# A change to a kernel

A Trainium2 kernel in raw Bass. Each change is traced through the code before it is run; then its result is given, and at the end why.

## The inputs

From the reference program:

~~~python
kernel_name = 'mk_macaron_d2_jaxref_r8_c2bab6'
~~~

The reference program's inputs, by name, type and shape:

~~~text
L0_attn_x: float32 [4, 1024, 128]
L0_attn_qkv_w: float32 [384, 128]
L0_attn_qkv_b: float32 [384]
L0_attn_proj_w: float32 [128, 128]
L0_attn_proj_b: float32 [128]
L0_ffn_W_r: float32 [128, 128]
L0_ffn_W_k: float32 [128, 128]
L0_ffn_W_v: float32 [128, 128]
L0_ffn_mu_r: float32 [128]
L0_ffn_mu_k: float32 [128]
L1_attn_Wq: float32 [128, 128]
L1_attn_bq: float32 [128]
L1_attn_Wk: float32 [128, 128]
L1_attn_bk: float32 [128]
L1_attn_Wv: float32 [128, 128]
L1_attn_bv: float32 [128]
L1_attn_Wo: float32 [128, 128]
L1_attn_bo: float32 [128]
L1_ffn_norm_scale: float32 [128]
L1_ffn_w_router: float32 [8, 128]
L1_ffn_w_up: float32 [8, 512, 128]
L1_ffn_w_down: float32 [8, 128, 256]
~~~

## The kernel

This version passes the check below. Parts that the changes do not touch are left out, as marked.

~~~python
from contextlib import ExitStack
import numpy as np
import concourse.bass as bass
from concourse import mybir
F32 = mybir.dt.float32
BF16 = mybir.dt.bfloat16
I32 = mybir.dt.int32
U32 = mybir.dt.uint32
ALU = mybir.AluOpType
ACT_FN = mybir.ActivationFunctionType
AX_X = mybir.AxisListType.X
P = 128
BATCH, SEQ, DIM = 4, 1024, 128
TOKENS = BATCH * SEQ
TILES = TOKENS // P
TPB = SEQ // P
BANK = 512
TPG = BANK // P
GROUPS = TILES // TPG
HEADS, HD = 16, 8
VW = HD + 1
EXPERTS, TOPK, HIDDEN = 8, 2, 256
LN_EPS, RMS_EPS = 1e-5, 1e-6
GUESS = float(0x5F3759DF)
HALVES = 2
HALF = TILES // HALVES
# ... lines 27 to 29 left out
ROUTES = HALF * EXPERTS
SLOT_TILES = HALF * TOPK + EXPERTS - 1
SLOTS = SLOT_TILES * P
UNIT = 2
UNITS = (SLOT_TILES + UNIT - 1) // UNIT
# ... lines 35 to 46 left out
PAIRS = HEADS // 2
HPG = 4
HEAD_GROUPS = HEADS // HPG
# ... lines 50 to 52 left out
PIECES = (slice(0, BANK // 2), slice(BANK // 2, BANK))
SCORE_BANKS, PV_BANK, AUX = ((0, 1), (2, 3), (4, 5)), 6, 7
SIDE_BANK = 1
A_LAG, A_PROBS = 2, 3
# ... lines 57 to 65 stand in the diff
PAD = P // HPG
PRODUCT, SAME_BANK, OTHER = "uses the tensor engine", "goes on with its bank", "uses others only"
class Kernel:
# ... lines 69 to 71 left out
        self.count, self.use, self.after, self.count_at = [0] * 8, {}, {}, {}
    def fill(self, key, bank):
        self.use[key] = (bank, self.count[bank])
# ... lines 75 to 77 left out
        self.after[stage] = list(self.count)
def attention_queries(b):
    yield OTHER, ("norm", b, 0)
    for half in range(HALVES):
        yield PRODUCT, ("xt", b, half)
    def rotate(i):
        for which in range(2):
# ... lines 85 to 92 left out
def attention_values(b):
    for half in range(HALVES):
        yield PRODUCT, ("val", b, half, 0)
        yield SAME_BANK, ("val", b, half, 1)
# ... lines 97 to 105 stand in the diff
        yield OTHER, ("stats", b, half)
def linear_prepare(g):
    yield PRODUCT, ("lxt", g)
# ... lines 109 to 127 left out
def turn_of(works, count=2):
    out, products = [], 0
    for work in sorted(works, key=lambda one: one[0][0] != SAME_BANK)[:count]:
# ... lines 131 to 141 left out
def side_mix(j):
    yield OTHER, ("mn", j)
    yield PRODUCT, ("mt", j)
    yield OTHER, ("md", j)
    yield OTHER, ("mx", j)
    yield PRODUCT, ("mk", j)
    yield PRODUCT, ("mr", j)
    yield PRODUCT, ("mv", j)
    yield OTHER, ("ms", j)
# ... lines 151 to 155 left out
def after_each_other(first, second, lag):
    first, second = list(first), list(second)
    out = first[:lag]
    first = first[lag:]
    while first or second:
        out += first[:1] + second[:1]
        first, second = first[1:], second[1:]
# ... lines 163 to 181 left out
def plan_start(k):
# ... lines 183 to 185 left out
    side = [(kind, g) for kinds in (("mn",), ("mt",), ("mk", "mr"), ("mv",), ("ms",)) for g in (2, 3) for kind in kinds]
    later = [("x_stats", g) for g in range(4, GROUPS)]
    for _, piece in attention_queries(0):
# ... lines 189 to 193 left out
    bound, shift = [piece for _, piece in attention_maxima(0)]
# ... lines 195 to 197 left out
    for piece in k.start:
        if piece[0] in MIX_BANKS:
# ... lines 200 to 204 left out
def plan_attention(k):
    k.true_after = {}
    works, k.a_plan, k.a_sums = [], [], []
    begin = {0: [list(attention_queries(1)) + list(attention_maxima(1))]}
# ... lines 209 to 211 left out
    done, next_batch = set(), 2
    for b in range(1, BATCH):
        begin.setdefault(STEPS_PER_BATCH * (b - 1) + A_LAG + 1, []).append(list(attention_values(b)))
    scatters = []
    for n in range(len(A_STEPS) + A_LAG):
        out, sums = [], None
        for work in begin.get(n, []):
            works.insert(len(works) if work[0][1][0] in ("norm", "factors", "mn") else 0, work)
# ... lines 220 to 229 stand in the diff
                mix += side_mixes(FIRST_MIXES + 2 * b, FIRST_MIXES + 2 * b + 2)
                begin.setdefault(n + 1, []).append(mix)
        if ("ms", FIRST_MIXES + HALF_GROUPS - 1) in out:
            routes = list(route_part(0, 0, HALF)) + list(route_part(0, 1, 0)) + list(route_slots(0))
            begin.setdefault(n + 1, []).append(routes)
        if ("ms", SIDE_MIXES - 3) in out:
            begin.setdefault(n + 1, []).append(list(route_part(1, 0, TPB)))
        if scatters and n % 2 == 0:
# ... lines 238 to 254 stand in the diff
        if key := bank_key(piece):
            k.banks.fill(key, AUX)
    for b in range(BATCH):
# ... lines 258 to 264 left out
    if piece[0] in MIX_BANKS:
        return (piece[0], 1, piece[1])
    if piece[0] in ("xt", "norms", "bound", "max", "div", "turn", "proj"):
        return piece
    if piece[0] in ("lxt", "lz", "lv", "lkt", "lstate", "ldiv", "lturn", "lproj", "rext", "rscore", "rcount"):
        return piece
    return None
def plan_linear(k):
    works, k.l_plan, k.l_sums = [], [], []
    first, second = k.l_more, list(linear_prepare(1))
# ... lines 275 to 283 left out
        r, at = divmod(i, HALF)
        pair = gathers[TOPK * (i - (UNITS + early) // TOPK):][:TOPK] if i >= (UNITS + early) // TOPK else []
        n = 0
        for j, piece in enumerate(pair):
# ... lines 288 to 294 left out
    routes, scatters = [], []
# ... lines 296 to 299 left out
        for piece in pieces:
# ... lines 301 to 304 left out
    for n in range(len(L_STEPS) + L_LAG):
        before, state, sums = [], None, None
# ... lines 307 to 328 left out
        if n >= L_LAG and L_STEPS[n - L_LAG][2] == HEAD_GROUPS - 1:
            sums = (n - L_LAG) // HEAD_GROUPS
            works.insert(0, list(linear_finish(sums)))
        extra = later.get(n, []) + scatters[:1]
        scatters = scatters[1:]
# ... lines 334 to 339 left out
        if ("rplace", 2) in extra:
            scatters = transfers("scat", 2)
# ... lines 342 to 346 left out
def unit_width(u):
    return min(UNIT, SLOT_TILES - u * UNIT)
def plan_loop(k, r):
    slots = [[] for _ in range(2 * (UNITS + 3))]
    for g in range(HALF_GROUPS):
# ... lines 352 to 358 stand in the diff
        for u, piece in enumerate(transfers("gath", r - 1)[:UNITS]):
            slots[2 * u].append(piece)
        for at in range(UNITS // TOPK):
# ... lines 362 to 370 left out
    scatters = []
    for n, out in enumerate(slots):
        if r == 0 or r == 2:
            out += turn_of(works, 4)
# ... lines 375 to 381 stand in the diff
                scatters = transfers("scat", r + 1)
# ... lines 383 to 391 stand in the diff
    for u in range(UNITS + 3):
        first, second = plan[u]
        if u < UNITS:
            k.banks.fill(("egt", r, u), 0)
        for piece in first:
# ... lines 397 to 401 left out
        for piece in second:
# ... lines 403 to 409 left out
    for bank in range(8):
        if k.banks.after[stage][bank]:
            E.wait_ge(k.free[bank], k.banks.after[stage][bank])
def dve_then(V, k, instruction):
    dve_need(V, k, dve_mark(k, instruction))
# ... lines 415 to 428 left out
        instruction = V.bn_stats(out=k.stats[:, t, :], in_=k.x[:, t, :])
    dve_then(V, k, instruction)
    for t in range(g * TPG, (g + 1) * TPG):
        instruction = V.bn_aggr(out=k.moments[:, t, :], in_=k.stats[:, t, :])
    k.moments_done = dve_mark(k, instruction)
def dve_inverse_root(V, k, out, var, bits, part, fix):
# ... lines 435 to 437 left out
    for step in range(3):
        dve_then(V, k, V.tensor_tensor(fix, part, out, ALU.mult))
        dve_then(V, k, V.tensor_tensor(fix, fix, out, ALU.mult))
        done = dve_mark(k, V.scalar_tensor_tensor(out, fix, 1.5, out, ALU.add, ALU.mult))
# ... lines 442 to 444 left out
def dve_norm_factors(V, k, tiles=slice(0, TILES)):
# ... lines 446 to 453 left out
        instruction = V.tensor_scalar(out[:, i, :], k.x[:, t, :], k.moments[:, t, 0:1], k.rstd[:, t:t + 1],
                                      ALU.subtract, ALU.mult)
    instruction.then_inc(ready, 1)
def pe_turn_group(T, k, key, source):
    bank, n = k.use[key]
    if n:
        T.wait_ge(k.free[bank], n)
    for i in range(TPG):
        instruction = T.transpose(k.ps[:, bank, i * P:(i + 1) * P], source(i), k.ident[:, :])
    instruction.then_inc(k.full[bank], 1)
# ... lines 464 to 466 left out
        at = slice(g * TPG, (g + 1) * TPG)
# ... lines 468 to 493 left out
    kind, g = piece[0], piece[1] if len(piece) > 1 else None
    if kind not in MIX_BANKS:
        return
    b, at = g // 2, (g % 2) * BANK
    bank, n = k.use[kind, 0, g]
# ... lines 499 to 525 left out
def dve_mix(V, k, piece):
    d = k.mix
    kind, g = piece[0], piece[1] if len(piece) > 1 else None
# ... lines 529 to 547 left out
        bank, n = k.use[kind, 0, g]
# ... lines 549 to 552 left out
        bank, n = k.use[kind, 0, g]
# ... lines 554 to 557 left out
    elif kind == "ms":
        V.wait_ge(k.mix_added, g + 1)
        dve_statistics(V, k, g)
def act_mix(A, k, piece):
    d = k.mix
    kind, g = piece[0], piece[1] if len(piece) > 1 else None
    if kind == "mt":
        b, at = g // 2, (g % 2) * BANK
        bank, n = k.use[kind, 0, g]
        A.wait_ge(k.full[bank], n + 1)
        A.activation(d.xt[:, b % 2, 1 + at:1 + at + BANK], k.ps[:, bank, :], ACT_FN.Copy).then_inc(k.free[bank], 1)
    elif kind == "mk":
        bank, n = k.use[kind, 0, g]
# ... lines 571 to 573 left out
        bank, n = k.use[kind, 0, g]
        A.wait_ge(k.full[bank], n + 1)
        A.activation(d.gate[:, g % 2, :], k.ps[:, bank, :], ACT_FN.Tanh, scale=0.5).then_inc(k.free[bank], 1)
def pool_mix(G, k, piece):
    d = k.mix
    if piece[0] == "mv":
        g = piece[1]
        bank, n = k.use["mv", 0, g]
        G.wait_ge(k.free[bank], n + 1)
# ... lines 583 to 589 stand in the diff
        kind, j = piece[0], piece[1] if len(piece) > 1 else None
        if kind not in MIX_BANKS:
            return
        key = (kind, 1, j)
        bank, n = k.use[key]
        if kind == "mt":
            T.wait_ge(k.mix_xn, FIRST_MIXES + j + 1)
# ... lines 597 to 609 left out
        elif kind == "mv":
            T.wait_ge(k.mix_act, FIRST_MIXES + j + 1)
# ... lines 612 to 616 left out
def dve_side_mix(V, k):
    d, mus = k.mix, k.const["mus"]
    def side(piece):
        kind, j = piece[0], piece[1] if len(piece) > 1 else None
        if kind == "factors":
            dve_norm_factors(V, k, slice(piece[1], piece[2]))
        if kind not in ("mn", "mt", "mx", "mk", "mv", "ms"):
            return
        at = (j % 2) * BANK
        xt = d.xt[:, j // 2 % 2, :]
        bank, n = k.use.get((kind, 1, j), (None, None))
        if kind == "mn":
            dve_normalise(V, k, side_group(j), side_areas(k, j)[0], k.mix_xn)
        elif kind == "mt":
            V.wait_ge(k.full[bank], n + 1)
            V.tensor_copy(xt[:, 1 + at:1 + at + BANK], k.ps[:, bank, :]).then_inc(k.free[bank], 1)
# ... lines 633 to 647 left out
        elif kind == "ms":
            V.wait_ge(k.mix_added, FIRST_MIXES + j + 1)
# ... lines 650 to 660 left out
def pool_side_mix(G, k):
    d = k.mix
    def side(piece):
        kind, j = piece[0], piece[1] if len(piece) > 1 else None
# ... lines 665 to 676 left out
        elif kind == "mv":
# ... lines 678 to 681 left out
            G.tensor_tensor(xg, xg, side_areas(k, j)[3], ALU.add).then_inc(k.mix_added, 1)
    return side
def pe_attention_side(T, k):
    d, w = k.attn, k.const["qk_w"]
    def side(piece):
        kind, b = piece[0], piece[1] if len(piece) > 1 else None
        if kind == "xt":
            T.wait_ge(k.a_xn, HALVES * b + piece[2] + 1)
            pe_turn_group(T, k, piece, lambda i: d.xn[:, i, :])
        elif kind == "rot":
            _, _, i, which, part = piece
# ... lines 693 to 704 left out
        elif kind == "norms":
# ... lines 706 to 709 left out
            T.wait_ge(k.a_square, 4 * b + i + 1)
            T.matmul(k.ps[:, bank, :], k.same_head[:, :], d.square[:, i % 2, :], start=True,
                     stop=True).then_inc(k.full[bank], 1)
        elif kind == "val":
            _, _, half, part = piece
# ... lines 715 to 726 left out
        elif kind == "bound":
            bank, n = k.use[piece]
            T.wait_ge(k.a_kof, b + 1)
# ... lines 730 to 733 left out
        elif kind == "max":
            bank, n = k.use[piece]
            T.wait_ge(k.a_shift, b + 1)
            if n:
                T.wait_ge(k.free[bank], n)
            with T.If(T.value_load(d.wide[0:1, b:b + 1], min_val=0, max_val=1) != 0):
                pe_true_maxima(T, k, b)
# ... lines 741 to 752 stand in the diff
            t_bank, t_n = k.use["turn", b, piece[2]]
            T.wait_ge(k.free[t_bank], t_n + 1)
            bank, n = k.use[piece]
# ... lines 756 to 764 left out
    side = pe_attention_side(T, k)
    for piece in k.start:
        pe_mix(T, k, piece)
        if piece[:2] == ("xt", 0):
            attention_loaded(T, k)
        side(piece)
def pe_attention(T, k):
# ... lines 772 to 778 stand in the diff
        for e in range(2):
            i = 2 * n + e
            if i >= 3:
                T.wait_ge(k.a_exp, i - 2)
            pair = 2 * group + e
            for s in range(2):
                rows = slice(s * STACK, s * STACK + QK_ROWS + MAX_ROWS)
# ... lines 786 to 802 stand in the diff
    all_banks_free(T, k, "start")
    T.wait_ge(k.a_pv_zero, 1)
    for n in range(len(A_STEPS) + A_LAG):
        if n < len(A_STEPS):
            scores(n, *A_STEPS[n])
        for piece in k.a_plan[n]:
# ... lines 809 to 820 left out
    for i, (pair, qt, s, half) in enumerate(TRUE_TURNS):
# ... lines 822 to 830 left out
    for i, (pair, qt, s, half) in enumerate(TRUE_TURNS):
# ... lines 832 to 839 left out
def dve_attention_side(V, k):
    d, bias = k.attn, k.const["attn_b"]
    def side(piece):
        kind, b = piece[0], piece[1] if len(piece) > 1 else None
        bank, n = k.use.get(bank_key(piece), (None, None))
        if kind == "norm":
            dve_normalise(V, k, HALVES * b + piece[2], d.xn[:, :, :], k.a_xn)
        elif kind == "xt":
            half = piece[2]
            V.wait_ge(k.full[bank], n + 1)
            V.tensor_copy(d.xt[:, half * BANK:(half + 1) * BANK], k.ps[:, bank, :]).then_inc(k.free[bank], 1)
            if half == 0:
                side(("norm", b, 1))
        elif kind == "rot" and piece[4]:
            _, _, i, which, _ = piece
# ... lines 855 to 863 left out
        elif kind == "split":
# ... lines 865 to 867 left out
            V.tensor_tensor(d.square[:, s, :], d.roped[:, s, :], d.roped[:, s, :], ALU.mult).then_inc(k.a_square, 1)
# ... lines 869 to 872 left out
            if b == 0:
                V.wait_ge(k.a_square, i + 1)
# ... lines 875 to 891 left out
        elif kind == "val" and piece[3]:
            half = piece[2]
# ... lines 894 to 900 stand in the diff
            dve_bound(V, k, b, bank, n)
        elif kind == "max":
            with V.If(V.value_load(d.wide[0:1, b:b + 1], min_val=0, max_val=1) != 0):
                dve_true_maxima(V, k, b)
            V.wait_ge(k.full[bank], n + 1)
            dve_then(V, k, V.tensor_copy(d.max_parts[:, 0, :], k.ps[:, bank, 0:P]))
# ... lines 907 to 920 stand in the diff
        elif kind == "proj":
            g = HALVES * b + piece[2]
# ... lines 923 to 931 left out
def dve_bound(V, k, b, bank, n):
# ... lines 933 to 944 left out
    V.tensor_scalar(d.by_head[:, 1, :], qk_head[:, :], d.low[:, 0:1], None, ALU.mult).then_inc(k.a_kof, 1)
# ... lines 946 to 952 left out
    V.tensor_scalar(d.neg_max[:, :, :].rearrange("p h q -> p (h q)"), k.zeros[:, 0:HEADS * TPB], d.low[:, 0:1], None,
                    ALU.add).then_inc(k.a_shift, 1)
    V.wait_ge(k.a_shift, b + 1)
def dve_start(V, k):
    side = dve_attention_side(V, k)
    for piece in k.start:
        dve_mix(V, k, piece)
        if piece[:2] == ("norm", 0):
            V.wait_ge(k.rope_in, 32)
            V.wait_ge(k.a_filled, 1)
            attention_loaded(V, k)
            V.tensor_copy(k.same_head[:, :], k.const["same_head"][:, :])
        side(piece)
def dve_attention(V, k):
    d = k.attn
    side = dve_attention_side(V, k)
    V.wait_ge(k.free[PV_BANK], k.banks.after["start"][PV_BANK])
    V.memset(k.ps[:, PV_BANK, :], 0.0).then_inc(k.a_pv_zero, 1)
    dve_router(V, k)
    mix, route = dve_side_mix(V, k), dve_route(V, k)
    for n in range(len(A_STEPS) + A_LAG):
        for piece in k.a_plan[n]:
            side(piece)
# ... lines 976 to 985 stand in the diff
        act_mix(A, k, piece)
        if piece == ("mr", 1):
# ... lines 988 to 1000 left out
def act_attention(A, k):
    d = k.attn
    mix, route = act_side_mix(A, k), act_route(A, k)
    all_loaded(A, k)
    A.wait_ge(k.mix_added, FIRST_MIXES)
    for n in range(len(A_STEPS) + A_LAG):
        for e in range(2 if n < len(A_STEPS) else 0):
            i = 2 * n + e
            A.wait_ge(k.a_score, i + 1)
            banks = SCORE_BANKS[i % 3]
            A.activation(d.probs[:, n % A_PROBS, 2 * e * BANK:2 * (e + 1) * BANK],
                         k.ps[:, banks[0]:banks[1] + 1, :].rearrange("p a n -> p (a n)"), ACT_FN.Exp,
                         scale=HD ** -0.5).then_inc(k.a_exp, 1)
        for piece in k.a_plan[n]:
            mix(piece)
            route(piece)
# ... lines 1017 to 1023 stand in the diff
    for n in range(2):
        for s in range(2):
            half = slice(s * STACK + 32, (s + 1) * STACK)
            rows = d.stack[n][half, 1, :, :].rearrange("p r t -> p (r t)").bitcast(F32)
            A.activation(rows, k.pair[half, 0:1].broadcast_to([32, PAIRS * SEQ // 2]), ACT_FN.Copy).then_inc(k.a_blank, 1)
# ... lines 1029 to 1031 left out
        kind, b = piece[0], piece[1] if len(piece) > 1 else None
# ... lines 1033 to 1048 left out
    side = pool_attention_side(G, k)
    for piece in k.start:
        pool_mix(G, k, piece)
        side(piece)
def pool_attention(G, k):
    side = pool_attention_side(G, k)
    mix, route = pool_side_mix(G, k), pool_route(G, k)
    all_loaded(G, k)
    attention_loaded(G, k)
    for n, pieces in enumerate(k.a_plan):
        for piece in pieces:
            side(piece)
            mix(piece)
            if piece[0] == "scat":
                G.wait_ge(k.a_exp, 2 * n)
# ... lines 1064 to 1066 left out
def sp_attention(S, k, expert_w):
    d = k.attn
    def write_parts(b, i):
        qk, half = divmod(i, HALVES)
        done = k.a_parts_out[i % 2]
        for s in range(2):
            out = k.dram["parts"][b % 2, qk, s, :, :, half * BANK:(half + 1) * BANK].rearrange("k p t -> p k t")
            source = d.parts[s * STACK:(s + 1) * STACK, i % 2, :, :]
            if qk == 0:
                S.dma_start(out[:, 0:3, :], source).then_inc(done, 16)
            else:
                S.dma_start(out[:, 0:2, :], source[:, 0:2, :]).then_inc(done, 16)
                S.dma_start(out[:, 2:4, :], source[:, 0:3:2, :]).then_inc(done, 16)
# ... lines 1080 to 1087 left out
    for b in range(BATCH):
        for i in range(4):
# ... lines 1090 to 1094 left out
            if half:
                for other in range(2):
                    S.wait_ge(k.a_parts_out[other], parts_out(b, i) + PARTS_OUT[qk])
                if b >= 2:
                    S.wait_ge(k.a_score, 2 * STEPS_PER_BATCH * (b - 1))
                stack_parts(b, qk)
        bank, n = k.use["max", b]
# ... lines 1102 to 1110 left out
    for slots in k.dram["slots"]:
# ... lines 1112 to 1119 left out
        kind, r = piece[0], piece[1] if len(piece) > 1 else 0
# ... lines 1121 to 1147 left out
def dve_route(V, k):
# ... lines 1149 to 1154 left out
    def side(piece):
        kind, r = piece[0], piece[1] if len(piece) > 1 else 0
        half, s = r % 2, r % 2
        bank, n = k.use.get(piece, (None, None))
# ... lines 1159 to 1260 left out
        elif kind == "lfac":
            first = half * HALF + piece[2] * TPG
# ... lines 1263 to 1267 left out
        kind, r = piece[0], piece[1] if len(piece) > 1 else 0
        half, s = r % 2, r % 2
        bank, n = k.use.get(piece, (None, None))
# ... lines 1271 to 1292 left out
        kind, r = piece[0], piece[1] if len(piece) > 1 else 0
        half, s = r % 2, r % 2
# ... lines 1295 to 1320 left out
        kind, r = piece[0], piece[1] if len(piece) > 1 else 0
# ... lines 1322 to 1329 left out
    V.tensor_copy(k.before[:, :], k.const["before"][:, :])
    V.tensor_scalar(k.router[:, :], k.const["router"][:, :], k.const["norm_scale"][:, 0:1], None,
                    ALU.mult).then_inc(k.router_ready, 1)
def pe_loop(T, k, r):
# ... lines 1334 to 1343 left out
        bank, n = k.use["egt", r, u]
# ... lines 1345 to 1360 left out
        bank, n = k.use["eht", r, u]
# ... lines 1362 to 1370 left out
    def down(u):
        h_bank, h_n = k.use["eht", r, u]
        bank, n = k.use["edown", r, u]
# ... lines 1374 to 1385 left out
    for u in range(UNITS + 3):
        first, second = k.e_plan[r][u]
# ... lines 1388 to 1392 left out
        for piece in first:
# ... lines 1394 to 1396 left out
        for piece in second:
# ... lines 1398 to 1404 left out
def dve_loop(V, k, r):
# ... lines 1406 to 1411 left out
        bank, n = k.use["egt", r, u]
# ... lines 1413 to 1422 left out
    for u in range(UNITS + 3):
        first, second = k.e_plan[r][u]
        if u < UNITS:
            turn(u)
        for piece in first:
# ... lines 1428 to 1430 left out
        for piece in second:
            side(piece)
def act_loop(A, k, r):
# ... lines 1434 to 1444 left out
        bank, n = k.use["eht", r, u]
# ... lines 1446 to 1450 left out
        bank, n = k.use["edown", r, u]
# ... lines 1452 to 1455 left out
    for u in range(UNITS + 3):
        first, second = k.e_plan[r][u]
        for piece in first:
# ... lines 1459 to 1461 left out
        for piece in second:
# ... lines 1463 to 1470 left out
        bank, n = k.use[key]
# ... lines 1472 to 1483 left out
def sp_loop(S, k, r, result):
    d = k.loop
    side = sp_route(S, k, result)
    slots, results = (k.dram[name][r % 2].rearrange("(n p) c -> p n c", p=P) for name in ("slots", "results"))
    def load(u):
# ... lines 1489 to 1492 left out
        S.dma_start(k.moe.gathered[:, u % NG, 0:unit_width(u), :],
                    slots[:, u * UNIT:u * UNIT + unit_width(u), :]).then_inc(k.e_gather[u % NG], 16)
    def store(u):
        bank, n = k.use["edown", r, u]
        S.wait_ge(k.free[bank], n + 1)
        S.dma_start(results[:, u * UNIT:u * UNIT + unit_width(u), :],
# ... lines 1499 to 1505 stand in the diff
    for u in range(AHEAD):
        load(u)
    for u in range(UNITS + 3):
        first, second = k.e_plan[r][u]
        if u + AHEAD < UNITS:
            load(u + AHEAD)
        for piece in first:
# ... lines 1513 to 1515 left out
        for piece in second:
# ... lines 1517 to 1522 left out
    bank, n = k.use[key]
# ... lines 1524 to 1526 left out
def pe_linear_side(T, k):
# ... lines 1528 to 1530 left out
    def side(piece):
        kind, g = piece[0], piece[1] if len(piece) > 1 else None
# ... lines 1533 to 1561 left out
        elif kind == "ldiv":
            u, first = g, g % TPB == 0
# ... lines 1564 to 1579 left out
        elif kind == "lturn":
            h_bank, h_n = k.use["ldiv", g * TPG + TPG - 1]
            T.wait_ge(k.free[h_bank], h_n + 1)
# ... lines 1583 to 1592 left out
def pe_linear(T, k):
    d = k.lin
    side = pe_linear_side(T, k)
    def take(key):
        return pe_take(T, k, key)
    def scores(n, g, c):
        if c == 0:
            T.wait_ge(k.l_k, g + 1)
            T.wait_ge(k.l_masked[0], (HPG - 1) * (g + 1))
            T.wait_ge(k.l_masked[1], g + 1)
        tokens = slice(c * P, (c + 1) * P)
        for gr in range(HEAD_GROUPS):
            bank = take(("lscore", n + gr))
            if gr % 2:
                T.matmul(k.ps[:, bank, :], d.hide[:, :], d.later[:, :, :].rearrange("p j t -> p (j t)"), start=True,
                         stop=False)
        for gr in range(HEAD_GROUPS):
            rows = slice(32 * gr, 32 * (gr + 1))
            T.matmul(k.ps[:, gr, :], d.k[rows, g % NQ, tokens],
                     d.qz[rows, g % NQ, c, :, :].rearrange("p j t -> p (j t)"), start=not gr % 2,
                     stop=True).then_inc(k.full[gr], 1)
    def weighted_sums(n, g, c, gr):
        u = g * TPG + c
        out = k.ps[:, L_OUT[u % 2], gr * P:(gr + 1) * P]
        if c == gr == 0:
            v_bank, v_n = k.use["lv", g]
            T.wait_ge(k.free[v_bank], v_n + 1)
        s_bank, s_n = k.use["lscore", n]
        T.wait_ge(k.free[s_bank], s_n + 1)
        for j in range(HPG):
            instruction = T.matmul(out[PAD * j:PAD * j + VW, :], d.v[:, g % NQ, c, gr * HPG + j, :],
                                   d.scores[:, n % NS, j * P:(j + 1) * P], start=True, stop=True)
        instruction.then_inc(k.l_av, 1)
# ... lines 1626 to 1628 left out
    for piece in k.l_first:
        side(piece)
    for n in range(len(L_STEPS) + L_LAG):
        before, state, after, extra = k.l_plan[n]
        for piece in before:
# ... lines 1634 to 1638 left out
        for piece in after:
            side(piece)
        for piece in extra:
# ... lines 1642 to 1644 left out
    for piece in k.l_left:
        side(piece)
        route(piece)
def dve_linear_side(V, k):
    d = k.lin
    rows = k.const["lin_rows"]
    def side(piece):
        kind, g = piece[0], piece[1] if len(piece) > 1 else None
        bank, n = k.use.get(bank_key(piece), (None, None))
# ... lines 1654 to 1669 left out
        elif kind == "lsum":
# ... lines 1671 to 1674 left out
            out, done = ((d.q, k.l_q), (d.k, k.l_k))[i]
            V.tensor_tensor(out[:, g % NQ, :], d.z[:, i, :], d.rest[:, i, :], ALU.add).then_inc(done, 1)
        elif kind == "lstate":
            u = g
            total, before = d.total[:, u % NST, :], d.total[:, (u + NST - 1) % NST, :]
# ... lines 1680 to 1688 left out
        elif kind == "ldiv":
            u = g
            gg, c = divmod(u, TPG)
            got = k.ps[:, bank, 0:HEADS * VW].rearrange("p (h c) -> p h c", c=VW)
# ... lines 1693 to 1712 left out
    side = dve_linear_side(V, k)
    for bank in L_OUT:
        V.wait_ge(k.free[bank], k.banks.after["loop1"][bank])
        instruction = V.memset(k.ps[:, bank, :], 0.0)
# ... lines 1717 to 1720 left out
    for piece in k.l_first:
        side(piece)
    for n in range(len(L_STEPS) + L_LAG):
        before, state, after, extra = k.l_plan[n]
        for piece in before:
# ... lines 1726 to 1734 left out
        for piece in after:
            side(piece)
        for piece in extra:
            route(piece)
    for piece in k.l_left:
# ... lines 1740 to 1744 left out
        kind, g = piece[0], piece[1] if len(piece) > 1 else None
        bank, n = k.use.get(bank_key(piece), (None, None))
# ... lines 1747 to 1780 left out
def act_linear(A, k):
    d = k.lin
    side, route = act_linear_side(A, k), act_route(A, k)
    A.wait_ge(k.l_v_one, 1)
    for piece in k.l_first:
        side(piece)
    for n in range(len(L_STEPS) + L_LAG):
        before, _, after, extra = k.l_plan[n]
        for piece in before:
            side(piece)
        if n < len(L_STEPS) and n % 2:
            bank, fill = k.use["lscore", n]
            A.wait_ge(k.full[bank], fill + 1)
            A.activation(d.scores[:, n % NS, :], k.ps[:, bank, :], ACT_FN.Relu).then_inc(k.free[bank], 1)
        for piece in after:
# ... lines 1796 to 1798 left out
        if k.l_sums[n] is not None:
            u = k.l_sums[n]
            A.wait_ge(k.l_av, HEAD_GROUPS * (u + 1))
            A.activation(d.sums[:, u % 2, :], k.ps[:, L_OUT[u % 2], :], ACT_FN.Copy).then_inc(k.l_sums_out, 1)
# ... lines 1803 to 1805 left out
def pool_linear_side(G, k):
    d = k.lin
    def side(piece):
        kind, g = piece[0], piece[1] if len(piece) > 1 else None
        if kind == "lmask" and piece[2] == 0:
            j = HPG - 1
            G.wait_ge(k.l_q, g + 1)
            G.tensor_scalar(d.qz[:, g % NQ, :, j, :], d.q[:, g % NQ, :].rearrange("p (t c) -> p t c", t=TPG),
                            k.const["head_in_four"][:, j:j + 1], None, ALU.mult).then_inc(k.l_masked[1], 1)
# ... lines 1815 to 1820 left out
        elif kind == "lstate":
# ... lines 1822 to 1824 left out
            total = d.total[:, u % NST, :].rearrange("p (j c) -> p j c", j=HPG)[:, None, :, :].broadcast_to([P, HEAD_GROUPS, HPG, VW])
# ... lines 1826 to 1845 left out
class Stage:
    def __init__(self, nc, ctx, name):
        self.nc, self.ctx, self.name = nc, ctx, name
    def sbuf(self, name, shape, dtype=F32):
        return self.ctx.enter_context(self.nc.sbuf_tensor(f"{self.name}_{name}", shape, dtype))
# ... lines 1851 to 1860 left out
def mix_areas(k):
# ... lines 1862 to 1868 left out
    m.side = [[gathered[:, 0, :], gathered[:, 1, :], xrt[:, 0, :], xrt[:, 1, :]], [k.room[i][:, 0, :] for i in range(4)]]
    for own in m.side:
        own[0] = own[0].rearrange("p (t c) -> p t c", t=TPG)
    m.difference, m.mixed_k = k.room[5][:, 0, :], k.room[5][:, 1, :]
# ... lines 1873 to 1879 stand in the diff
    d.roped = k.room[3]
    d.square = k.room[4][:, 0, :].bitcast(BF16).rearrange("p (s n) -> p s n", s=2)
    area = k.moe.xr[:, 1, :, :].rearrange("p t c -> p (t c)")
    d.parts = area[:, 0:3 * BANK].bitcast(BF16).rearrange("p (s i n) -> p s i n", s=2, i=3)
    d.half_max = area[:, 3 * BANK:3 * BANK + HEADS * TPB * HALVES].rearrange("p (h q k) -> p h q k", h=HEADS, q=TPB)
    d.longest, d.k_sum, d.tops, d.both = (d.sbuf(n, [P, size]) for n, size in (("longest", 2 * HALVES), ("k_sum", HALVES),
                                                                              ("tops", 2), ("both", 2)))
# ... lines 1887 to 1897 stand in the diff
    N8, N2, E8 = [P, HALF, EXPERTS], [P, HALF, TOPK], [P, EXPERTS, HALF]
    d.root_var, d.root, d.root_part, d.root_fix = (d.sbuf(n, [P, 2, HALF]) for n in ("root_var", "root", "root_part", "root_fix"))
    d.root_bits = d.sbuf("root_bits", [P, 2, HALF], I32)
    d.keep = d.sbuf("keep", [P, HALVES, 2, HALF])
    d.xr, d.xrt = d.sbuf("xr", [P, HALVES, HALF, DIM]), d.sbuf("xrt", [P, 2, BANK])
    d.score, d.key, d.scored2 = (d.sbuf(n, N8) for n in ("score", "key", "scored2"))
# ... lines 1904 to 1915 stand in the diff
def loop_buffers(nc, ctx, room, heads_out):
    d = Stage(nc, ctx, "loop")
    d.y = heads_out[:, :, :, :].rearrange("p s (v i) c -> p (s v) i c", i=UNIT)
# ... lines 1919 to 1944 left out
def macaron_kernel(nc, t):
    k = Kernel()
    with ExitStack() as ctx:
        def sbuf(name, shape, dtype=F32):
            return ctx.enter_context(nc.sbuf_tensor(name, shape, dtype))
        def signal(name):
            return ctx.enter_context(nc.semaphore(name))
# ... lines 1952 to 1970 left out
        with ExitStack() as early:
            k.cos, k.sin = (k.moe.xr[:, 0, i * TPB:(i + 1) * TPB, :].rearrange("p t c -> p (t c)") for i in range(2))
            k.attn = attention_buffers(nc, early, k)
            k.stack.append(early.enter_context(nc.sbuf_tensor("stack1", [P, 2, PAIRS, SEQ], BF16)))
# ... lines 1975 to 1979 left out
        k.dram = {
            "parts": nc.dram_tensor("qk_parts", [2, 2, 2, SLOT_COUNT, STACK, SEQ], BF16, kind="Internal").ap(),
            "maxima": nc.dram_tensor("row_maxima", [BATCH, 2, P, P], BF16, kind="Internal").ap(),
            "slots": [nc.dram_tensor(f"slots{h}", [SLOTS, DIM], F32, kind="Internal").ap() for h in range(HALVES)],
            "results": [nc.dram_tensor(f"results{h}", [SLOTS, DIM], F32, kind="Internal").ap() for h in range(HALVES)],
        }
        k.free, k.full = signals("bank_free", 8), signals("bank_full", 8)
        k.dve_step, k.dve_steps, k.dve_waited = signal("dve_step"), 0, 0
# ... lines 1988 to 1990 left out
        k.mix_in, k.attn_in, k.late_in, k.rope_in, k.pool_filled, k.router_ready = (
            signal(n) for n in ("mix_in", "attn_in", "late_in", "rope_in", "pool_filled", "router_ready"))
# ... lines 1993 to 2000 stand in the diff
        k.true_scored, k.true_reduced = signals("true_scored", BATCH), signals("true_reduced", BATCH)
        k.expert_in = signal("expert_in")
        k.e_xr, k.e_both, k.e_gap, k.e_gap_act, k.e_slots, k.e_offsets, k.e_silu, k.e_kept, k.e_merged = (
# ... lines 2004 to 2027 left out
        with nc.Block() as block:
            @block.tensor
            def _(T):
# ... lines 2031 to 2037 left out
            def _(V):
# ... lines 2039 to 2050 left out
            def _(A):
# ... lines 2052 to 2060 left out
            def _(G):
# ... lines 2062 to 2066 left out
                for r in range(ROUNDS):
                    if r == 1:
                        G.memset(k.lin.v[:, :, :, :, HD:VW], 1.0).then_inc(k.l_v_one, 1)
# ... lines 2070 to 2076 left out
            def _(S):
# ... lines 2078 to 2113 left out
def layout(i):
    c = np.ascontiguousarray
    order = stack_order()
# ... lines 2117 to 2149 left out
~~~

## The check

Each version is built for the chip and then run in the instruction-level simulator with its race detector on. The run must end, and the outputs must be finite and agree with the reference within bounds. A version can fail by a data race, a semaphore race, a deadlock, NaN or inf, wrong values, a read of memory that it has not written, or a refusal by the build. The simulator fills memory that was never written with NaN and refuses most reads of bytes that still belong to an earlier tile.

## Change 1, to the kernel above

~~~diff
--- before.py
+++ after.py
@@ -57,9 +57,11 @@
 FIRST_MIXES, FIRST_AT = 4, {2: 0, 3: 48}
 SIDE_MIXES = 2 * GROUPS - FIRST_MIXES
 MIX_BANKS = ("mt", "mk", "mr", "mv")
-A_STEPS = [(b, group, half, kt) for b in range(BATCH) for group in range(HEAD_GROUPS) for half in range(HALVES)
+SUBS = 2
+GROUP_PAIRS, PV_STEPS, STRIP = HEAD_GROUPS // SUBS, SUBS * TPB, SUBS * VW
+A_STEPS = [(b, half, group, kt) for b in range(BATCH) for half in range(HALVES) for group in range(HEAD_GROUPS)
            for kt in range(TPB)]
-STEPS_PER_BATCH = len(A_STEPS) // BATCH
+STEPS_PER_BATCH, BATCH_AHEAD = len(A_STEPS) // BATCH, 32
 L_LAG, L_START, NQ, NS, NST = HEAD_GROUPS, 1, 3, 8, 3
 L_STEPS = [(g, c, gr) for g in range(GROUPS) for c in range(TPG) for gr in range(HEAD_GROUPS)]
 L_OUT = (4, 5)
@@ -97,9 +99,9 @@
 def attention_maxima(b):
     yield PRODUCT, ("bound", b)
     yield PRODUCT, ("max", b)
-def attention_divide(b, group, half):
-    yield PRODUCT, ("div", b, group, half)
-    if group == HEAD_GROUPS - 1:
+def attention_divide(b, half, groups):
+    yield PRODUCT, ("div", b, groups, half)
+    if groups == GROUP_PAIRS - 1:
         yield PRODUCT, ("turn", b, half)
         yield PRODUCT, ("proj", b, half)
         yield OTHER, ("rest",)
@@ -220,10 +222,12 @@
         out = turn_of(works)
         done.update(out)
         b = next_batch
-        if b < BATCH and {("max", b - 1), ("val", b - 1, 1, 1), ("factors", b * TPB, (b + 1) * TPB)} <= done:
+        if b < BATCH and n >= STEPS_PER_BATCH * (b - 1) - BATCH_AHEAD and {("max", b - 1), ("val", b - 1, 1, 1), ("factors", b * TPB, (b + 1) * TPB)} <= done:
             begin.setdefault(n + 1, []).append(list(attention_queries(b)) + list(attention_maxima(b)))
             next_batch += 1
         for piece in out:
+            if piece == ("stats", BATCH - 1, 0):
+                begin.setdefault(n + 1, []).append([(OTHER, ("factors", TILES - TPB, TILES - TPG))] + list(side_mix(SIDE_MIXES - 2)))
             if piece[0] == "stats" and piece[2] == HALVES - 1:
                 b = piece[1]
                 mix = [(OTHER, ("factors", b * TPB, (b + 1) * TPB))]
@@ -238,17 +242,23 @@
             out.append(scatters.pop(0))
         if ("rplace", 0) in out:
             scatters = transfers("scat", 0)
-        if n >= A_LAG and A_STEPS[n - A_LAG][3] == TPB - 1:
-            sums = A_STEPS[n - A_LAG][:3]
-            works.insert(0, list(attention_divide(*sums)))
+        if n >= A_LAG and (n - A_LAG) % PV_STEPS == PV_STEPS - 1:
+            b, half, group, _ = A_STEPS[n - A_LAG]
+            sums = b, half, group // SUBS
+            if n + 2 < len(A_STEPS) + A_LAG:
+                begin.setdefault(n + 2, []).append(list(attention_divide(*sums)))
+            else:
+                works.insert(0, list(attention_divide(*sums)))
         k.a_plan.append(out)
         k.a_sums.append(sums)
     k.a_left = works
-    assert [work[0][1] for work in works] == [("div", BATCH - 1, HEAD_GROUPS - 1, HALVES - 1)] and not scatters, (works, scatters)
+    assert [work[0][1] for work in works] == [("div", BATCH - 1, GROUP_PAIRS - 1, HALVES - 1)] and not scatters, (works, scatters)
     order = [piece for out in k.a_plan for piece in out]
+    assert ("ms", SIDE_MIXES - 2) in order
     for b in range(1, BATCH):
         assert any(("max", b) in out for out in k.a_plan[:STEPS_PER_BATCH * b])
     for b in range(2, BATCH):
+        assert not any(("max", b) in out for out in k.a_plan[:STEPS_PER_BATCH * (b - 1) + 1])
         assert order.index(("norm", b, 0)) > max(order.index(("factors", b * TPB, (b + 1) * TPB)), order.index(("norms", b - 1, 3)),
                                                  order.index(("val", b - 1, 1, 1)))
     for piece in [p for out in k.a_plan for p in out]:
@@ -352,7 +362,7 @@
         slots[5 + 2 * g].append(("keep", r, g))
     works = []
     if r == 0:
-        works = k.a_left + [[(OTHER, ("factors", TILES - TPB, TILES - TPG))] + list(side_mix(SIDE_MIXES - 2))]
+        works = k.a_left
     elif r == 2:
         works = [list(route_part(3, 1, TPB)) + list(route_slots(3))]
     else:
@@ -375,7 +385,7 @@
             out += scatters if n == len(slots) - 1 else scatters[:1]
             scatters = scatters[1:]
             if ("stats", BATCH - 1, HALVES - 1) in out:
-                works.insert(1, [(OTHER, ("factors", TILES - TPG, TILES))] + list(side_mix(SIDE_MIXES - 1)))
+                works.insert(0, [(OTHER, ("factors", TILES - TPG, TILES))] + list(side_mix(SIDE_MIXES - 1)))
             if ("ms", SIDE_MIXES - 1) in out:
                 works.append(list(route_part(1, 1, TPB)) + list(route_slots(1)))
             if ("rplace", r + 1) in out:
@@ -383,9 +393,6 @@
         elif r == 1 and ("lnorm", 0) in [piece for one in slots[:n] for piece in one]:
             if k.l_more[0][1][0] not in ("lexp", "lln") or n >= 2 * (UNITS + 1):
                 out.append(k.l_more.pop(0)[1])
-    if r == 0:
-        order = [piece for out in slots for piece in out]
-        assert order.index(("mx", SIDE_MIXES - 1)) > max(order.index((kind, SIDE_MIXES - 2)) for kind in ("mk", "mr"))
     assert not works and (r != 2 or ("rweight", 3) in [piece for one in slots for piece in one])
     plan = [(slots[2 * u], slots[2 * u + 1]) for u in range(UNITS + 3)]
     k.e_plan[r] = plan
@@ -583,7 +590,7 @@
         xg = k.x[:, g * TPG:(g + 1) * TPG, :].rearrange("p t c -> p (t c)")
         G.tensor_tensor(xg, xg, d.value[:, g % 2, :], ALU.add).then_inc(k.mix_added, 1)
 def side_areas(k, j):
-    return k.mix.side[j >= SIDE_MIXES - 2]
+    return k.mix.side[j >= SIDE_MIXES - 1]
 def pe_side_mix(T, k):
     d, w = k.mix, k.const["mix_w"]
     def side(piece):
@@ -741,12 +748,12 @@
             T.transpose(k.ps[:, bank, 0:P], d.neg_max[:, :, :].rearrange("p h q -> p (h q)"),
                         k.ident[:, :]).then_inc(k.full[bank], 1)
         elif kind == "div":
-            _, _, group, half = piece
-            at = (b * HEAD_GROUPS + group) * HALVES + half
+            _, _, groups, half = piece
+            at = (b * HALVES + half) * GROUP_PAIRS + groups
             T.wait_ge(k.a_sums_out, at + 1)
-            pe_turn_group(T, k, piece, lambda i: d.sums[:, at % 2, i * P:(i + 1) * P])
+            pe_turn_group(T, k, piece, lambda i: d.sums[:, i * P:(i + 1) * P])
         elif kind == "turn":
-            h_bank, h_n = k.use["div", b, HEAD_GROUPS - 1, piece[2]]
+            h_bank, h_n = k.use["div", b, GROUP_PAIRS - 1, piece[2]]
             T.wait_ge(k.free[h_bank], h_n + 1)
             pe_turn_group(T, k, piece, lambda i: d.heads_out[:, piece[2], i, :])
         elif kind == "proj":
@@ -772,7 +779,7 @@
     d = k.attn
     side = pe_attention_side(T, k)
     T.wait_ge(k.a_filled, 1)
-    def scores(n, b, group, half, kt):
+    def scores(n, b, half, group, kt):
         if group == half == kt == 0:
             T.wait_ge(k.a_stack_in[b % 2], STACK_IN * (b // 2 + 1))
             T.wait_ge(k.a_max_in, 32 * (b + 1))
@@ -786,17 +793,19 @@
                 instruction = T.matmul(k.ps[:, SCORE_BANKS[i % 3][s], :], d.stack[b % 2][rows, 1, pair, kt * P:(kt + 1) * P],
                                        d.stack[b % 2][rows, 0, pair, half * BANK:(half + 1) * BANK], start=True, stop=True)
             instruction.then_inc(k.a_score, 1)
-    def weighted_sums(n, b, group, half, kt):
+    def weighted_sums(n, b, half, group, kt):
+        at = n % PV_STEPS
         T.wait_ge(k.a_exp, 2 * n + 2)
-        if kt == 0:
+        if at == 0:
             if group == half == 0:
                 v_bank, v_n = k.use["val", b, HALVES - 1]
                 T.wait_ge(k.free[v_bank], v_n + 1)
             if n:
-                T.wait_ge(k.a_sums_out, n // TPB)
+                T.wait_ge(k.a_sums_out, n // PV_STEPS)
         for j in range(HPG):
-            instruction = T.matmul(k.ps[32 * j:32 * j + VW, PV_BANK, :], d.v[:, b % 2, kt, HPG * group + j, :],
-                                   d.probs[:, n % A_PROBS, j * BANK:(j + 1) * BANK], start=kt == 0, stop=kt == TPB - 1)
+            first = (HPG * group + j) * STRIP + (0, VW - STRIP)[group % SUBS]
+            instruction = T.matmul(k.ps[32 * j:32 * j + STRIP, PV_BANK, :], d.v[:, b % 2, kt, first:first + STRIP],
+                                   d.probs[:, n % A_PROBS, j * BANK:(j + 1) * BANK], start=at == 0, stop=at == PV_STEPS - 1)
         instruction.then_inc(k.a_pv, 1)
     mix, route = pe_side_mix(T, k), pe_route(T, k)
     all_loaded(T, k)
@@ -894,7 +903,7 @@
             bank, n = k.use[piece[:3]]
             V.wait_ge(k.full[bank], n + 1)
             v_bias = k.const["attn_rows"][:, 0, :].rearrange("p (h d) -> p h d", h=HEADS)
-            V.tensor_tensor(d.v[:, b % 2, half * TPG:(half + 1) * TPG, :, 0:HD],
+            V.tensor_tensor(d.v_heads[:, b % 2, half * TPG:(half + 1) * TPG, :, 0:HD],
                             k.ps[:, bank, :].rearrange("p (t h d) -> p t h d", t=TPG, h=HEADS),
                             v_bias[:, None, :, :].broadcast_to([P, TPG, HEADS, HD]), ALU.add).then_inc(k.free[bank], 1)
         elif kind == "bound":
@@ -907,14 +916,18 @@
             V.tensor_tensor(d.max_parts[:, 1, :], k.ps[:, bank, 0:P], d.max_parts[:, 0, :],
                             ALU.subtract).then_inc(k.free[bank], 1)
         elif kind == "div":
-            _, _, group, half = piece
-            s = half % 2
+            _, _, groups, half = piece
             V.wait_ge(k.full[bank], n + 1)
             got = k.ps[:, bank, :].rearrange("p (t j c) -> p t j c", t=TPG, j=HPG)
-            dve_then(V, k, V.reciprocal(d.inv[:, s, :, :], got[:, :, :, HD]))
-            V.tensor_tensor(d.heads_out[:, half, :, group * 32:(group + 1) * 32].rearrange("p t (j d) -> p t j d", d=HD),
-                            got[:, :, :, 0:HD], d.inv[:, s, :, :, None].broadcast_to([P, TPG, HPG, HD]),
-                            ALU.mult).then_inc(k.free[bank], 1)
+            for sub in range(SUBS):
+                instruction = V.reciprocal(d.inv[:, groups, sub, :, :], got[:, :, :, sub * VW + HD])
+            dve_then(V, k, instruction)
+            for sub in range(SUBS):
+                group = SUBS * groups + sub
+                instruction = V.tensor_tensor(
+                    d.heads_out[:, half, :, group * 32:(group + 1) * 32].rearrange("p t (j d) -> p t j d", d=HD),
+                    got[:, :, :, sub * VW:sub * VW + HD], d.inv[:, groups, sub, :, :, None].broadcast_to([P, TPG, HPG, HD]), ALU.mult)
+            instruction.then_inc(k.free[bank], 1)
         elif kind == "turn":
             V.wait_ge(k.full[bank], n + 1)
             V.tensor_copy(d.proj_in[:, :], k.ps[:, bank, :]).then_inc(k.free[bank], 1)
@@ -976,10 +989,10 @@
             mix(piece)
             route(piece)
         if k.a_sums[n]:
-            b, group, half = k.a_sums[n]
-            at = (b * HEAD_GROUPS + group) * HALVES + half
-            V.wait_ge(k.a_pv, TPB * (at + 1))
-            V.tensor_copy(d.sums[:, at % 2, :], k.ps[:, PV_BANK, :]).then_inc(k.a_sums_out, 1)
+            b, half, groups = k.a_sums[n]
+            at = (b * HALVES + half) * GROUP_PAIRS + groups
+            V.wait_ge(k.a_pv, PV_STEPS * (at + 1))
+            V.tensor_copy(d.sums[:, :], k.ps[:, PV_BANK, :]).then_inc(k.a_sums_out, 1)
 def act_start(A, k):
     d = k.attn
     for piece in k.start:
@@ -1017,7 +1030,9 @@
 def pool_blanks(G, k):
     d = k.attn
     G.memset(k.mix.xt[:, :, 0:1], 0.0).then_inc(k.mix_zero, 1)
-    G.memset(d.v[:, :, :, :, HD:VW], 1.0).then_inc(k.a_filled, 1)
+    G.memset(d.v[:, :, :, :], 0.0).then_inc(k.a_zeroed, 1)
+    G.wait_ge(k.a_zeroed, 1)
+    G.memset(d.v_heads[:, :, :, :, HD:VW], 1.0).then_inc(k.a_filled, 1)
 def act_blanks(A, k):
     d = k.attn
     A.wait_ge(k.pool_filled, 1)
@@ -1499,7 +1514,7 @@
                     d.y[:, u % NG, 0:unit_width(u), :]).then_inc(k.e_store[u % NG], 16)
     S.wait_ge(k.e_scattered[r % 2], 16 * HALF * TOPK * (r // 2 + 1))
     if r == 0:
-        S.wait_ge(k.mix_added, FIRST_MIXES + SIDE_MIXES - 2)
+        S.wait_ge(k.mix_added, FIRST_MIXES + SIDE_MIXES - 1)
     if r >= 2:
         for s in range(RING):
             S.wait_ge(k.e_back[s], 16 * TOPK * HALF // RING * (r - 1))
@@ -1873,7 +1888,8 @@
 def attention_buffers(nc, ctx, k):
     d = Stage(nc, ctx, "attn")
     d.stack = k.stack
-    d.v = d.sbuf("v", [P, 2, TPB, HEADS, VW])
+    d.v = d.sbuf("v", [P, 2, TPB, HEADS * STRIP])
+    d.v_heads = d.v[:, :, :, :].rearrange("p s t (h c) -> p s t h c", h=HEADS)
     d.probs = d.sbuf("probs", [P, A_PROBS, HPG * BANK])
     d.xn, d.xt = k.room[0][:, 0, :].rearrange("p (t c) -> p t c", t=TPG), k.room[1][:, :, :].rearrange("p s n -> p (s n)")
     d.t_cos, d.t_sin = k.room[2][:, 0, :], k.room[2][:, 1, :]
@@ -1887,11 +1903,11 @@
     d.mean, d.high, d.low = (d.sbuf(n, [P, 1]) for n in ("mean", "high", "low"))
     d.by_head, d.neg_max = d.sbuf("by_head", [P, 2, HEADS]), d.sbuf("neg_max", [P, HEADS, TPB])
     d.wide = d.sbuf("wide", [P, BATCH], I32)
-    d.max_parts = d.sbuf("max_parts", [P, 2, P], BF16)
-    d.sums = d.sbuf("sums", [P, 2, BANK])
-    d.inv = d.sbuf("inv", [P, 2, TPG, HPG])
+    d.max_parts = k.const["same_head"][:, :].bitcast(BF16).rearrange("p (k q) -> p k q", k=2)
+    d.sums = k.room[4][:, 1, :]
+    d.inv = d.sbuf("inv", [P, GROUP_PAIRS, SUBS, TPG, HPG])
     d.heads_out = d.sbuf("heads_out", [P, HALVES, TPG, DIM])
-    d.proj_in = d.sbuf("proj_in", [P, BANK])
+    d.proj_in = k.room[0][:, 1, :]
     return d
 def experts_buffers(nc, ctx):
     d = Stage(nc, ctx, "moe")
@@ -1904,12 +1920,15 @@
     d.hot = [d.sbuf(n, N8) for n in ("hot1", "hot2")]
     d.top, d.pick, d.gap = d.sbuf("top", [P, 2, HALF]), d.sbuf("pick", [P, HALF]), d.sbuf("gap", [P, HALF])
     d.weight, d.both = d.sbuf("weight", [P, HALVES, HALF, TOPK]), d.sbuf("both", N8, BF16)
-    d.total, d.running, d.base = (d.sbuf(n, E8) for n in ("total", "running", "base"))
+    counts = d.sbuf("counts", [P, 3 * ROUTES])
+    d.total, d.running, d.base = (counts[:, i * ROUTES:(i + 1) * ROUTES].rearrange("p (e t) -> p e t", e=EXPERTS)
+                                  for i in range(3))
     d.count, d.tiles, d.first, d.ends = (d.sbuf(n, [P, EXPERTS]) for n in ("count", "tiles", "first", "ends"))
     d.count_i = d.sbuf("count_i", [P, EXPERTS], I32)
     d.place, d.slot_f = d.sbuf("place", N8), d.sbuf("slot_f", N2)
     d.slot = d.sbuf("slot", [P, HALVES, HALF, TOPK], U32)
-    d.ended, d.expert = d.sbuf("ended", [P, SLOT_TILES, EXPERTS]), d.sbuf("expert", [P, SLOT_TILES])
+    d.ended = counts[:, 0:SLOT_TILES * EXPERTS].rearrange("p (n e) -> p n e", e=EXPERTS)
+    d.expert = d.sbuf("expert", [P, SLOT_TILES])
     d.offsets = d.sbuf("offsets", [P, HALVES, SLOT_TILES], I32)
     d.gathered = d.sbuf("gathered", [P, NG, UNIT, DIM])
     return d
@@ -1993,8 +2012,8 @@
         k.a_rounded, k.a_less = signal("a_rounded"), signal("a_less")
         k.mix_xn, k.mix_act, k.mix_added, k.mix_zero, k.mix_weights, k.mix_relu, k.mix_diff, k.mix_inputs = (
             signal("mix_" + n) for n in ("xn", "act", "added", "zero", "weights", "relu", "diff", "inputs"))
-        k.a_filled, k.a_xn, k.a_square, k.a_kof, k.a_shift, k.a_sums_out, k.a_exp, k.a_score, k.a_pv = (
-            signal("a_" + n) for n in ("filled", "xn", "square", "kof", "shift", "sums_out", "exp", "score", "pv"))
+        k.a_zeroed, k.a_filled, k.a_xn, k.a_square, k.a_kof, k.a_shift, k.a_sums_out, k.a_exp, k.a_score, k.a_pv = (
+            signal("a_" + n) for n in ("zeroed", "filled", "xn", "square", "kof", "shift", "sums_out", "exp", "score", "pv"))
         k.a_pv_zero, k.a_roped, k.a_parts, k.a_max_out, k.a_max_in, k.a_added, k.a_blank = (
             signal("a_" + n) for n in ("pv_zero", "roped", "parts", "max_out", "max_in", "added", "blank"))
         k.a_stack_in, k.a_parts_out = signals("a_stack_in", 2), signals("a_parts_out", 2)
~~~

### Trace

1. Diff in order.
   - Constants: `SUBS=2`, `GROUP_PAIRS=2`, `PV_STEPS=16`, `STRIP=18`; `A_STEPS` becomes batch, half, group, kt; `BATCH_AHEAD=32`.
   - `attention_divide` keys become ("div", b, groups, half).
   - `plan_attention`: later queries for b>=2, side mix 10 moved in from loop 0, divide begun at n+2, new asserts.
   - `plan_loop(0)`: works is `a_left` only; an ordering assert goes.
   - `side_areas`: only j=11 uses `room`.
   - PE, DVE: single `d.sums`, 18-row products into PV_BANK, two-part reciprocal and multiply.
   - Pool: zero `d.v`, new semaphore `a_zeroed`, then ones.
   - SP: loop 0 waits for `mix_added` 15 instead of 14.
   - Buffers: `v` doubled; `max_parts`, `sums`, `proj_in`, `ended` become views.

2. Weights. `first = (HPG*group+j)*STRIP + (0, VW-STRIP)[group % SUBS]`. Group 0, j=0: 0..17, head 0's eight values, its one, nine zeros. Group 1, j=0: 72-9=63..80, where 63..71 are head 3's zeros and 72..80 are head 4. Group 3, j=3: 15*18-9=261..278, inside 288. Rows 0..8 of each quadrant therefore collect the even group and rows 9..17 the odd one.

3. Accumulation. Steps 0..15 are b 0, half 0, groups 0 and 1. `start=at == 0` acts at steps 0, 16, ..., 240. Per the Trainium skill's PSUM page, a first_mm clears the bits of the bank in the written quadrants; each j owns one quadrant at 32j, M=18, so the four starts do not clear one another. At step 8 the odd group begins without a clear and adds to rows where zero products were written. Finite probabilities times zero add nothing. Rows 18..31 hold the zeros of `V.memset(k.ps[:, PV_BANK, :], 0.0)`.

4. Who writes the zeros and ones? Pool memsets all of `d.v`, waits for `a_zeroed` 1, then writes `v_heads[..., 8:9]` and raises `a_filled`. The wait orders the overlapping writes. PE has `T.wait_ge(k.a_filled, 1)` in `pe_attention`, DVE has the same wait in `dve_start` before any value write. Values fill only `0:HD`, so zeros persist. Closed.

5. PV handshake. `a_pv` rises once per step. First copy: DVE waits for 16, copies, `a_sums_out`=1. Step 16 waits for 16//16=1. Step 128: at=8 on PE, produced after a_pv 128. Last copy n=257: (257-2)%16=15, at=(3*2+1)*2+1=15, wait 256. PE needs the value in the div piece and, where there is a next strip, at its first step, and DVE's copy needs nothing from either. No cycle.

6. Is single `d.sums` overwritten while PE still transposes it? The copy at n=17 schedules its div at n=19; the next copy is at n=33. In the div piece DVE executes `V.wait_ge(k.full[bank], n + 1)`, raised by the last of the four transposes. DVE handles that piece before the n=33 copy if it is planned within 14 steps; div is inserted at the head of `works`, and `turn_of` takes two works. The final one, 257, goes to `a_left`, with no later copy. Closed.

7. Division. `got` is [P,4,4,32]; denominators are columns 8 and 17, heads 0:8 and 9:17. `d.inv[:, groups, sub]` is [P,4,4]. Both reciprocals precede the `dve_then` on the second; ScalarE/VectorE queues are strict FIFO by the PSUM page, so the second's completion covers the first. The last multiply frees the bank. "turn" waits on the key ("div", b, 1, half), which matches the yielded tuple.

8. Batch dependencies under the new order. Steps per batch stay 4*2*8=64. The first step still has group=half=kt=0, so the stack and maximum waits fire. SP's stack reuse waits for `a_score` 128*(b-1), all scores of batch b-2. Could the true-maximum branch make PE wait for SP while SP waits for later scores? The new assert keeps ("max", 2) out of plans 0..64, so PE has issued step 63. For b=2 work may begin at 33, for b=3 at 97. Whether about thirty pieces reach past 64 and 128 depends on `attention_queries` and `turn_of`, whose bodies are partly left out; an assert settles it at build, and the margin looks narrow.

9. Side mix 10. It starts after stats(3,0): sums at n=225, div at 227, then turn, proj, rest, stats near 231. Its factors cover tiles 24..27, which these statistics produce. It should finish inside 258 steps, and `("ms", SIDE_MIXES - 2) in order` checks that. Its area is now `gathered` and `xrt`. Gathered: SP loads in loop 0 only after `mix_added` >= 4+12-1=15, exactly mixes 0..3 and side 0..10. Closed.

10. Is `xrt` also in use by routing? Route (1,0,8) starts after ms 9, which follows stats(2,1) near n=199 by about 17 pieces, so near 217, and goes to the head of `works`; mix 10 follows near 232. Overlap looks avoided by plan order, but the routing lines touching `xrt` are left out. Mix 11 still has `room`, so the loop load and routing stay clear of it. The removed assert compared mx 11 with mk/mr 10; mix 10 is now wholly in the earlier stage.

11. New views. `sums` = room[4][:,1,:], beside `square` in room[4][:,0,:] (1024 bf16 = 512 words): disjoint. `proj_in` = room[0][:,1,:], beside `xn` in [:,0,:]: disjoint; side areas take only [:,0,:] of rooms 0..3 and `difference` takes room[5]. `proj_in` reuse goes through the same bank waits. Loop's own use of `room` is left out.

12. `max_parts` over const same_head: 128 fp32 = 256 bf16 = 2x128. The only printed reader, `V.tensor_copy(k.same_head...)`, is on DVE at the first norm, before batch 0's "max" piece on the same FIFO queue with many waits between. Closed as printed.

13. `ended`: 39*8=312 words of 384, over total, running and 56 words of base. It is sound if slot places are read first; those lines are left out.

14. Space: `v` +9216, `inv` +128, minus 512 (max_parts), 4096 (sums), 2048 (proj_in), 1248 (ended): +1440 bytes per partition summed over tensors. The total cannot be formed.

15. Weighing: the arithmetic, keys and semaphore counts close. The remaining doubts are the planner asserts, the `xrt` and `room` overlaps, and the `ended` view, each resting on left-out lines with no printed contradiction. The riskiest new access is the copy into single `d.sums`, closed by the `full[bank]` wait in the div piece. The forecast is a pass.

Verdict before the run: it passes the check (chance of passing: 73 in 100).

### Result

The version passed the check. It also gave the right result on a Trainium2 chip.

## Why change 1 passed

A near version failed with a semaphore race:

~~~text
SemaphoreRace: SP (I-22649) increments semaphore 155:a_max_in from 96 to 112 and is not ordered after PE (I-4173)'s wait for it >= 96, which can be met by SP (I-22609) (incremented it to 80), SP (I-22610) (incremented it to 96) and also by SP (I-22610) (incremented it to 96) and this update: on hardware the wait may pass after either.
~~~

From that version to this one:

~~~diff
--- before.py
+++ after.py
@@ -62,5 +62,5 @@
 A_STEPS = [(b, half, group, kt) for b in range(BATCH) for half in range(HALVES) for group in range(HEAD_GROUPS)
            for kt in range(TPB)]
-STEPS_PER_BATCH = len(A_STEPS) // BATCH
+STEPS_PER_BATCH, BATCH_AHEAD = len(A_STEPS) // BATCH, 32
 L_LAG, L_START, NQ, NS, NST = HEAD_GROUPS, 1, 3, 8, 3
 L_STEPS = [(g, c, gr) for g in range(GROUPS) for c in range(TPG) for gr in range(HEAD_GROUPS)]
@@ -223,5 +223,5 @@
         done.update(out)
         b = next_batch
-        if b < BATCH and {("max", b - 1), ("val", b - 1, 1, 1), ("factors", b * TPB, (b + 1) * TPB)} <= done:
+        if b < BATCH and n >= STEPS_PER_BATCH * (b - 1) - BATCH_AHEAD and {("max", b - 1), ("val", b - 1, 1, 1), ("factors", b * TPB, (b + 1) * TPB)} <= done:
             begin.setdefault(n + 1, []).append(list(attention_queries(b)) + list(attention_maxima(b)))
             next_batch += 1
@@ -259,4 +259,5 @@
         assert any(("max", b) in out for out in k.a_plan[:STEPS_PER_BATCH * b])
     for b in range(2, BATCH):
+        assert not any(("max", b) in out for out in k.a_plan[:STEPS_PER_BATCH * (b - 1) + 1])
         assert order.index(("norm", b, 0)) > max(order.index(("factors", b * TPB, (b + 1) * TPB)), order.index(("norms", b - 1, 3)),
                                                  order.index(("val", b - 1, 1, 1)))
~~~

The easiest place to break was the planner's choice of when a later batch's row maxima are made. At the first step of batch b, PE executes `T.wait_ge(k.a_max_in, 32 * (b + 1))`, on one semaphore for all batches. The value 96 is batch 2's wait, at step 128.

In the near version SP's I-22649, the step from 96 to 112, was not ordered after that PE wait (I-4173). By its values it belongs to batch 3. The rule is the message's: a wait must not be one that a later increment, ordered after neither the wait nor the increments it counted, can also meet.

The differing lines hold batch b's work back: `n >= STEPS_PER_BATCH * (b - 1) - BATCH_AHEAD` starts it no earlier than plan 33 for b=2 and 97 for b=3. The new assert then refuses any ("max", b) in plans 0..64 or 0..128. PE issues `scores(n, *A_STEPS[n])` before plan n's pieces, so its "max" product for batch 3 follows the wait at step 128. SP's transfer for batch 3 is likely chained behind that product; its lines are partly left out.

The older kernel had the same ungated condition and passed. Why is not printed; likely its 32 divides, now 16, delayed those queries. Not run.

The DMA skill page warns that transfers sharing a semaphore can satisfy a wait early. The near version was not run on a chip.

The trace in hindsight. The forecast was right, but the shared `a_max_in` counter, the real hazard, was never examined. Step 8 came nearest: it named the new assert, yet gave it a different purpose, a true-maximum branch deadlock.

Step 8's "so PE has issued step 63" is true but says less than the assert gives: with ("max", 2) at plan 65 or later, PE has issued step 65, past the wait at step 64. Step 5 is false in "Step 128: at=8 on PE": 128 % 16 gives `at` = 0; the 8 is the `a_sums_out` value waited for.

The pass settles the assert margin of step 8 and, for the simulator, the overlaps in steps 10, 11 and 13, which rested on left-out lines. The chip run gave the right result too.

To carry over. When a change moves a plan so that one batch's preparation can start earlier, check for each shared counting semaphore that the next batch's increment is ordered after the previous batch's wait or after the increments that wait counted, as with `a_max_in` here.
